# A change to a kernel

A Trainium2 kernel in raw Bass. Each change is traced through the code before it is run; then its result is given, and at the end why.

## The inputs

From the reference program:

~~~python
kernel_name = 'mk_macaron_d1_jaxref_r8_b66e17'
~~~

The reference program's inputs, by name, type and shape:

~~~text
L0_attn_x: float32 [4, 512, 128]
L0_attn_ln1_g: float32 [128]
L0_attn_ln1_b: float32 [128]
L0_attn_wq: float32 [128, 128]
L0_attn_wk: float32 [128, 128]
L0_attn_wv: float32 [128, 128]
L0_attn_wo: float32 [128, 128]
L0_attn_ln2_g: float32 [128]
L0_attn_ln2_b: float32 [128]
L0_attn_w1: float32 [128, 512]
L0_attn_w2: float32 [512, 128]
L0_ffn_router_W: float32 [128, 8]
L0_ffn_router_b: float32 [8]
L0_ffn_W1: float32 [8, 128, 512]
L0_ffn_b1: float32 [8, 512]
L0_ffn_W2: float32 [8, 512, 128]
L0_ffn_b2: float32 [8, 128]
~~~

## The kernel

This version passes the check below. Parts that the changes do not touch are left out, as marked.

~~~python
import numpy as np
import concourse.bass as bass
from concourse import mybir
from contextlib import ExitStack
P = 128
D = 128
B = 4
S = 512
TOK = B * S
T = TOK // P
GT = S // P
NG = T // GT
NE = 8
F = 512
FC = F // P
H = 16
DH = D // H
LEVELS = 256
HALF = LEVELS // 2
NT = (TOK + NE * (P - 1)) // P
RING = 4
AHEAD = RING + 2
EPS = 1e-5
MAGIC = 1.5 * 2.0 ** 23
QBASE = 2.0 ** 23
W1_AT, W2_AT, B1_AT, B2_AT, EW = 0, F, F + FC * D, F + FC * D + FC, F + FC * D + FC + D
def bc(ap, shape):
    return ap.broadcast_to(list(shape))
def macaron_kernel(nc, x_d, g1_d, b1_d, wq_d, wk_d, wv_d, wo_d, g2_d, b2_d, w1_d, w2_d,
                   rw_d, rb_d, ew1_d, eb1_d, ew2_d, eb2_d, out_d):
    f32, bf16 = mybir.dt.float32, mybir.dt.bfloat16
    i16, i32, u32 = mybir.dt.int16, mybir.dt.int32, mybir.dt.uint32
    ALU, ACT, AX = mybir.AluOpType, mybir.ActivationFunctionType, mybir.AxisListType.X
    x_v = x_d.rearrange("b (t p) d -> p (b t) d", p=P)
    out_v = out_d.rearrange("b (t p) d -> p (b t) d", p=P)
    xn_scr = nc.dram_tensor("xn_scratch", [TOK, D], f32, kind="Internal").ap()
    y_scr = nc.dram_tensor("y_scratch", [TOK + NT * P, D], f32, kind="Internal").ap()
# ... lines 38 to 40 left out
    with ctx:
        def sb(name, shape, dt=f32):
            return ctx.enter_context(nc.sbuf_tensor(name, shape, dt))
        def sem(name):
            return ctx.enter_context(nc.semaphore(name))
# ... lines 46 to 57 left out
        rw = sb("rw", [D, NE])
        rb = sb("rb", [P, NE])
# ... lines 60 to 62 left out
        ident = sb("ident", [P, P])
        ones_bf = sb("ones_bf", [P, P], bf16)
        before = sb("before", [P, P], bf16)
        bmask = sb("bmask", [P, H, DH])
        hmask = sb("hmask", [P, H])
        prefer = sb("prefer", [P, NE])
        ltE = sb("ltE", [P, NE, NE])
        rowid = sb("rowid", [P, P], bf16)
        tileid = sb("tileid", [P, NT])
        tokbase = sb("tokbase", [P, T], bf16)
        pcol = sb("pcol", [P, 1])
        padrow = sb("padrow", [P, NT])
        mhalf = sb("mhalf", [P, GT, 2])
        xnT = sb("xnT", [D, T, P])
        lg = sb("lg", [P, T, NE])
        lmax = sb("lmax", [P, T])
        ex = sb("ex", [P, T, NE])
        key = sb("key", [P, T, NE])
        kmax = sb("kmax", [P, T])
        oh = sb("oh", [P, T, NE], bf16)
# ... lines 83 to 85 left out
        cnt = sb("cnt", [P, NE])
        cm = sb("cm", [P, NE, NE])
        sx = sb("sx", [P, NE])
        send = sb("send", [P, NE])
        ek_c = sb("ek_c", [P, NT, NE])
        eidf = sb("eidf", [P, NT])
        eid = sb("eid", [P, NT], i32)
        v3 = sb("v3", [P, T, NE])
        pos = sb("pos", [P, T])
        qf = sb("qf", [P, T])
        rf = sb("rf", [P, T])
        empty = sb("empty", [P, NT])
        inq = sb("inq", [P, T, NT], bf16)
        inqt = sb("inqt", [P, T, NT], bf16)
        inqp = sb("inqp", [P, T, NT], bf16)
        inr = sb("inr", [P, T, P], bf16)
        srcu = sb("srcu", [P, NT], u32)
        dstu = sb("dstu", [P, NT], u32)
        Xg = sb("Xg", [P, RING, D])
        ewc = sb("ewc", [P, RING, EW])
        xT = sb("xT", [D, RING, P])
        hT = sb("hT", [P, RING, F])
# ... lines 108 to 127 left out
        bank = [ctx.enter_context(nc.psum_tensor(f"bank{i}", [P, 512], f32)) for i in range(8)]
# ... lines 129 to 133 left out
        const_ready = sem("const_ready")
        pool_chain = sem("pool_chain")
        dve_chain = sem("dve_chain")
        ebias_ready = sem("ebias_ready")
        eb1_T = sem("eb1_T")
        stats_ready = sem("stats_ready")
        rstd_ready = sem("rstd_ready")
# ... lines 141 to 144 left out
        logits_ps = sem("logits_ps")
        lg_ready = sem("lg_ready")
        ex_ready = sem("ex_ready")
        oh_ready = sem("oh_ready")
        rank_ps = sem("rank_ps")
        eid_ready = sem("eid_ready")
        inq_ready = sem("inq_ready")
        inr_ready = sem("inr_ready")
        src_ps = sem("src_ps")
        src_ready = sem("src_ready")
        dst_ready = sem("dst_ready")
        g_in = [sem(f"g_in{u}") for u in range(RING)]
        ewc_in = [sem(f"ewc_in{u}") for u in range(RING)]
        xg_T = sem("xg_T")
        xT_ready = sem("xT_ready")
# ... lines 160 to 162 left out
        y_ready = sem("y_ready")
        y_scattered = sem("y_scattered")
        yg_in = [sem(f"yg_in{g}") for g in range(NG)]
# ... lines 166 to 195 left out
        res_ready = sem("res_ready")
        out_ready = sem("out_ready")
        out_done = sem("out_done")
        LN = ([("m0", g) for g in range(NG)] + [("a", 0), ("a", 1)]
              + [k for b in range(B) for k in [("l", b - 1)] * (b >= 1) + [("a", b + 2)] * (b + 2 < B)]
              + [("l", B - 1)] + [("m1", g) for g in range(NG)])
        LN_AT = {k: i + 1 for i, k in enumerate(LN)}
        slots = [len(range(u, NT, RING)) for u in range(RING)]
        LOOPS = (NT - 3) // RING
        class Tile:
            def __init__(self, i, n):
                self.slot, self.round = n % RING, i + n // RING
                self.k, self.parity = i * RING + n, n % 2
        def expert_tiles(eng, step, loops=LOOPS):
            with eng.Fori(0, loops) as i:
                for n in range(RING):
                    step(i, n)
            for k in range(loops * RING, NT):
                step(loops, k - loops * RING)
        def left(i, n):
            return not isinstance(i, int) or i * RING + n < NT
        def xn_bank(m, g):
            return 1 if m else g % 2
        block = ctx.enter_context(nc.Block())
        @block.sync
        def _(sp):
            for g in range(NG):
                sp.dma_start(x[:, g * GT:(g + 1) * GT, :], x_v[:, g * GT:(g + 1) * GT, :]).then_inc(x_in[g], 16)
            sp.dma_start(rw[:, :], rw_d).then_inc(rw_in, 16)
            sp.dma_start(rb[:, :], rb_d.unsqueeze(0).broadcast_to([P, NE])).then_inc(rw_in, 16)
            sp.dma_start(eb1r[:, :], eb1_d.rearrange("e (c p) -> (e c) p", p=P)).then_inc(eb_in, 16)
            sp.dma_start(ew[:, :, B2_AT:EW], eb2_d.unsqueeze(0).broadcast_to([P, NE, D])).then_inc(ew_in, 16)
            sp.dma_start(ew[:, :, W1_AT:W1_AT + F], ew1_d.rearrange("e p f -> p e f")).then_inc(ew_in, 16)
            for e in range(NE):
                sp.dma_start(ew[:, e, W2_AT:B1_AT].rearrange("p (c d) -> p c d", d=D),
                             ew2_d[e, :, :].rearrange("(c p) d -> p c d", p=P)).then_inc(ew_in, 16)
            for dst, src in ((wq[:, :], wq_d), (wkv[:, 0:D], wk_d), (wkv[:, D:2 * D], wv_d), (wo[:, :], wo_d),
                             (w1[:, :], w1_d), (w2[:, :, :], w2_d.rearrange("(c p) d -> p c d", p=P))):
                sp.dma_start(dst, src).then_inc(w_in, 16)
            for j, v in enumerate((g1_d, b1_d, g2_d, b2_d)):
                sp.dma_start(gb[:, j:j + 1], v.rearrange("(d a) -> d a", a=1)).then_inc(w_in, 16)
            for m in range(2):
                for g in range(NG):
                    sp.wait_ge(xn_ready, m * NG + g + 1)
                    sp.dma_start(xn_scr_v[:, g * GT:(g + 1) * GT, :],
                                 xn[:, g * GT:(g + 1) * GT, :]).then_inc(xn_stored, 16)
                def load_weights(i, n):
                    t = Tile(i, n)
                    e = sp.value_load(eid[0:1, bass.ds(t.k, 1)], min_val=0, max_val=NE - 1)
                    sp.dma_start(ewc[:, t.slot, :], ew[:, bass.ds(e, 1), :].squeeze(1)).then_inc(ewc_in[t.slot], 16)
                sp.wait_ge(eid_ready, m + 1)
                if m == 0:
                    sp.wait_ge(ew_in, 16 * (2 + NE))
                    sp.wait_ge(ebias_ready, 1)
                for n in range(RING):
                    load_weights(0, n)
                def step(i, n):
                    t = Tile(i, n)
                    sp.wait_ge(y_ready, m * NT + 1 + t.k)
                    load_weights(i, n + RING)
                with sp.Fori(0, LOOPS - 1) as i:
                    for n in range(RING):
                        step(i, n)
                for k in range((LOOPS - 1) * RING, NT - RING):
                    step(LOOPS - 1, k - (LOOPS - 1) * RING)
                sp.wait_ge(y_scattered, 16 * NT * (m + 1))
                for g in range(NG):
                    sp.dma_start(Yg[:, g * GT:(g + 1) * GT, :],
                                 y_scr_v[:, g * GT:(g + 1) * GT, :]).then_inc(yg_in[g], 16)
            for g in range(NG):
                sp.wait_ge(out_ready, g + 1)
                sp.dma_start(out_v[:, g * GT:(g + 1) * GT, :], x[:, g * GT:(g + 1) * GT, :]).then_inc(out_done, 16)
            sp.wait_ge(out_done, 16 * NG)
        @block.gpsimd
        def _(pool):
            chain = [0]
            def link(ins):
                chain[0] += 1
                ins.then_inc(pool_chain, 1)
                pool.wait_ge(pool_chain, chain[0])
            g = nc.gpsimd
            g.memset(ident[:, :], 0.0).then_inc(pool_chain, 1)
            g.memset(ones_bf[:, :], 1.0).then_inc(pool_chain, 1)
            g.memset(bmask[:, :, :], 1.0).then_inc(pool_chain, 1)
# ... lines 280 to 287 left out
            def normaliser(at):
# ... lines 289 to 294 left out
                chain[0] += 2
                pool.wait_ge(pool_chain, chain[0])
                wide = 2 if kind == "a" else 1
                g.tensor_tensor(out=rstd[:, n * GT:(n + 1) * GT, 0:wide], in0=vin[:, a, :, 0:wide],
                                in1=mhalf[:, :, 0:wide], op=ALU.pow).then_inc(rstd_ready, 1)
            pool.wait_ge(const_ready, 2)
            for at in range(NG):
                normaliser(at)
            g.affine_select(out=before[:, :], in_=before[:, :], compare_op=ALU.is_gt, fill=0.0, base=0,
                            pattern=[[1, P]], channel_multiplier=-1).then_inc(const_ready, 1)
            g.affine_select(out=ltE[:, :, :], in_=ltE[:, :, :], compare_op=ALU.is_gt, fill=0.0, base=0,
                            pattern=[[1, NE], [-1, NE]], channel_multiplier=0).then_inc(const_ready, 1)
            g.iota(prefer[:, :], [[-1, NE]], base=NE, channel_multiplier=0,
                   allow_small_or_imprecise_dtypes=True).then_inc(const_ready, 1)
            g.iota(rowid[:, :], [[1, P]], base=0, channel_multiplier=0,
                   allow_small_or_imprecise_dtypes=True).then_inc(const_ready, 1)
            g.iota(tileid[:, :], [[1, NT]], base=0, channel_multiplier=0,
                   allow_small_or_imprecise_dtypes=True).then_inc(const_ready, 1)
            g.iota(tokbase[:, :], [[P, T]], base=0, channel_multiplier=0,
                   allow_small_or_imprecise_dtypes=True).then_inc(const_ready, 1)
            g.iota(pcol[:, :], [[0, 1]], base=1, channel_multiplier=1,
                   allow_small_or_imprecise_dtypes=True).then_inc(const_ready, 1)
            g.iota(padrow[:, :], [[P, NT]], base=TOK + 1, channel_multiplier=1,
                   allow_small_or_imprecise_dtypes=True).then_inc(const_ready, 1)
            for m_, pat in ((bmask[:, :, :], [[-DH, H], [0, DH]]), (hmask[:, :], [[-DH, H]])):
                link(g.affine_select(out=m_, in_=m_, compare_op=ALU.is_ge, fill=0.0, base=0,
                                     pattern=pat, channel_multiplier=1))
                g.affine_select(out=m_, in_=m_, compare_op=ALU.is_ge, fill=0.0, base=DH - 1,
                                pattern=[[-s_, n_] for s_, n_ in pat], channel_multiplier=-1).then_inc(const_ready, 1)
            g.memset(gelu_bias[:, :], -0.1 * HALF).then_inc(const_ready, 1)
            g.memset(vx[:, :, :, D:D + 1], 1.0).then_inc(ones_ready, 1)
            def move_rows(m):
                def gather(k):
                    if k >= RING:
                        pool.wait_ge(xg_T, m * NT + k - RING + 1)
                    g.indirect_dma_start(out=Xg[:, k % RING, :], out_offset=None, in_=xn_scr,
                                         in_offset=bass.IndirectOffsetOnAxis(ap=srcu[:, k:k + 1], axis=0)
                                         ).then_inc(g_in[k % RING], 16)
                def scatter(k):
                    pool.wait_ge(y_ready, m * NT + k + 1)
                    g.indirect_dma_start(out=y_scr, out_offset=bass.IndirectOffsetOnAxis(ap=dstu[:, k:k + 1], axis=0),
                                         in_=ysb[:, k, :], in_offset=None).then_inc(y_scattered, 16)
                pool.wait_ge(xn_stored, 16 * NG * (m + 1))
                pool.wait_ge(src_ready, m + 1)
                for k in range(AHEAD):
                    gather(k)
                pool.wait_ge(dst_ready, m + 1)
                for k in range(NT):
                    scatter(k)
                    if k + AHEAD < NT:
                        gather(k + AHEAD)
            def attention_input(b):
                normaliser(LN_AT["a", b] - 1)
                pool.wait_ge(rstd_ready, LN_AT["a", b])
                for j in range(GT):
                    t = b * GT + j
# ... lines 351 to 353 left out
            def residuals(b):
                pool.wait_ge(h2_ready, b + 1)
                g.tensor_tensor(out=xi[:, b * GT:(b + 1) * GT, :], in0=xi[:, b * GT:(b + 1) * GT, :],
                                in1=x[:, b * GT:(b + 1) * GT, :], op=ALU.add).then_inc(res_ready, 1)
# ... lines 358 to 370 left out
        def _(act):
            A = nc.scalar.activation
            def take_xn(m, g):
                act.wait_ge(xnT_ps, m * NG + g + 1)
                A(xnT[:, g * GT:(g + 1) * GT, :], bank[xn_bank(m, g)][:, :], ACT.Copy).then_inc(xnT_ready, 1)
            def exponentials(m):
                act.wait_ge(lg_ready, NG * (m + 1))
                A(ex[:, :, :], lg[:, :, :], ACT.Exp).then_inc(ex_ready, 1)
            def experts(m):
                def step(i, n):
                    t = Tile(i, n)
                    act.wait_ge(h_ps, m * NT + 1 + t.k)
                    for c in range(FC):
                        last = A(hT[:, t.slot, c * P:(c + 1) * P], bank[2 + t.parity][:, c * P:(c + 1) * P],
                                 ACT.Relu, bias=ewc[:, t.slot, B1_AT + c:B1_AT + c + 1])
                    last.then_inc(hT_ready, 1)
                expert_tiles(act, step)
# ... lines 388 to 390 left out
            experts(0)
            act.wait_ge(w_in, 16 * 10)
            act.wait_ge(ones_ready, 1)
            def norm1(b):
                act.wait_ge(h1T_ps, b + 1)
                A(h1T[:, b % 2, :], bank[0][:, :], ACT.Identity, scale=gb[:, 0:1], bias=gb[:, 1:2]
                  ).then_inc(h1T_ready, 1)
# ... lines 398 to 404 left out
            def take_q(b):
                s = b % 2
                act.wait_ge(q_ps, b + 1)
                A(eq[:, s, :], bank[2][:, :], ACT.Exp)
                A(rq[:, s, :], bank[2][:, :], ACT.Relu).then_inc(q_out, 1)
# ... lines 410 to 420 left out
            def norm2(b):
                act.wait_ge(h2T_ps, b + 1)
                A(h1T[:, b % 2, :], bank[0][:, :], ACT.Identity, scale=gb[:, 2:3], bias=gb[:, 3:4]
                  ).then_inc(h2T_ready, 1)
            def lookup(b):
                for c in range(FC):
                    act.wait_ge(qb_ready, b * FC + c + 1)
                    level = qb[:, c, :].bitcast(i16).rearrange("p (n two) -> p n two", two=2)[:, :, 0]
                    A(actT[:, b % 2, c, :], level, ACT.Gelu_apprx_tanh, scale=0.1,
                      bias=gelu_bias[:, 0:1]).then_inc(act_ready, 1)
# ... lines 431 to 443 left out
        @block.tensor
        def _(pe):
            mm = nc.tensor.matmul
            pe.wait_ge(eb_in, 16)
            pe.wait_ge(const_ready, 2)
            nc.tensor.transpose(bank[7][:, 0:NE * FC], eb1r[:, :], ident[0:NE * FC, 0:NE * FC]).then_inc(eb1_T, 1)
            pe.wait_ge(rw_in, 32)
            def turn_xn(m, g):
                pe.wait_ge(xn_ready, m * NG + g + 1)
                if g >= 2 - m:
                    pe.wait_ge(xnT_ready, m * NG + g - 1 + m)
                for j in range(GT):
                    last = nc.tensor.transpose(bank[xn_bank(m, g)][:, j * P:(j + 1) * P], xn[:, g * GT + j, :],
                                               ident[:, :])
                last.then_inc(xnT_ps, 1)
            def logits(m, g):
                pe.wait_ge(xnT_ready, m * NG + g + 1)
                if m * NG + g >= 1:
                    pe.wait_ge(lg_ready, m * NG + g)
                for j in range(GT):
                    last = mm(bank[5][:, j * NE:(j + 1) * NE], xnT[:, g * GT + j, :], rw[:, :], start=True, stop=True)
                last.then_inc(logits_ps, 1)
            def ranks(m):
                R = bank[3]
                pe.wait_ge(oh_ready, NG * (m + 1))
                pe.wait_ge(const_ready, 13)
                def spread(t):
                    n = T - t
                    return bc(oh[:, t, :].unsqueeze(1), [P, n, NE])
                mm(R[:, NE:(T + 1) * NE], ones_bf[:, :], spread(0), start=True, stop=False, skip_group_check=True)
                mm(R[:, 0:NE], before[:, :], oh[:, 0, :], start=False, stop=False, skip_group_check=True)
                mm(R[:, NE:T * NE], before[:, :], oh[:, 1:T, :], start=False, stop=False, skip_group_check=True)
                for t in range(1, T):
                    last = mm(R[:, (t + 1) * NE:(T + 1) * NE], ones_bf[:, :], spread(t),
                              start=False, stop=t == T - 1, skip_group_check=True)
                last.then_inc(rank_ps, 1)
            def sources(m):
                pe.wait_ge(inq_ready, m + 1)
                for t in range(T):
                    pe.wait_ge(inr_ready, m * T + t + 1)
                    mm(bank[4][:, 0:NT], inr[:, t, :], inqt[:, t, :], start=t == 0, stop=False)
                    last = mm(bank[4][:, 0:NT], inr[:, t, :], inqp[:, t, :], start=False, stop=t == T - 1)
                last.then_inc(src_ps, 1)
            def experts(m):
                def turn(i, n):
                    t = Tile(i, n)
                    pe.wait_ge(g_in[t.slot], 16 * (m * slots[t.slot] + 1 + t.round))
                    nc.tensor.transpose(bank[t.parity][:, 0:P], Xg[:, t.slot, :], ident[:, :]).then_inc(xg_T, 1)
                def up(i, n):
                    t = Tile(i, n)
                    pe.wait_ge(ewc_in[t.slot], 16 * (m * slots[t.slot] + 1 + t.round))
                    pe.wait_ge(xT_ready, m * NT + 1 + t.k)
                    for c in range(FC):
                        last = mm(bank[2 + t.parity][:, c * P:(c + 1) * P], ewc[:, t.slot, c * P:(c + 1) * P],
                                  xT[:, t.slot, :], start=True, stop=True)
                    last.then_inc(h_ps, 1)
                def down(i, n):
                    t = Tile(i, n)
                    pe.wait_ge(hT_ready, m * NT + 1 + t.k)
                    if not left(i, n + 1):
                        pe.wait_ge(y_ready, m * NT + t.k - 1)
                    for c in range(FC):
                        last = mm(bank[4 + t.parity][:, 0:D], hT[:, t.slot, c * P:(c + 1) * P],
                                  ewc[:, t.slot, W2_AT + c * D:W2_AT + (c + 1) * D], start=c == 0, stop=c == FC - 1)
                    last.then_inc(y_ps, 1)
                turn(0, 0)
                turn(0, 1)
                up(0, 0)
                def step(i, n):
                    if left(i, n + 2):
                        turn(i, n + 2)
                    if left(i, n + 1):
                        up(i, n + 1)
                    down(i, n)
                expert_tiles(pe, step)
# ... lines 519 to 521 left out
                    turn_xn(0, g + 1)
                logits(0, g)
            ranks(0)
            sources(0)
            experts(0)
            pe.wait_ge(w_in, 16 * 10)
            def turn1(b):
                pe.wait_ge(h1_ready, b + 1)
                for j in range(GT):
                    last = nc.tensor.transpose(bank[0][:, j * P:(j + 1) * P], h1[:, b % 2, j, :], ident[:, :])
                last.then_inc(h1T_ps, 1)
# ... lines 533 to 541 left out
            def queries(b):
                if b >= 1:
                    pe.wait_ge(q_out, b)
                mm(bank[2][:, :], wq[:, :], h1T[:, b % 2, :], start=True, stop=True).then_inc(q_ps, 1)
            def sum_kv(b):
                s = b % 2
                pe.wait_ge(phik_ready, b + 1)
                pe.wait_ge(v_out, b + 1)
                for j in range(GT):
                    last = mm(bank[5][:, 0:D + 1], phik[:, s, j, :], vx[:, s, j, :], start=j == 0, stop=j == GT - 1)
                last.then_inc(kvsum_ps, 1)
# ... lines 553 to 562 left out
            def turn_att(b):
                pe.wait_ge(att_ready, b + 1)
                for j in range(GT):
                    last = nc.tensor.transpose(bank[1][:, j * P:(j + 1) * P], att[:, b % 2, j, :], ident[:, :])
                last.then_inc(attT_ps, 1)
            def project(b):
                pe.wait_ge(attT_ready, b + 1)
                for j in range(GT):
                    last = mm(bank[6][:, j * P:(j + 1) * P], attT[:, b % 2, j * P:(j + 1) * P], wo[:, :],
                              start=True, stop=True)
                last.then_inc(wo_ps, 1)
# ... lines 574 to 622 left out
            turn_xn(1, NG - 1)
            logits(1, NG - 1)
            ranks(1)
            sources(1)
            experts(1)
        @block.vector
        def _(dve):
            chain = [0]
            v = nc.vector
            def link(ins):
                chain[0] += 1
                ins.then_inc(dve_chain, 1)
                dve.wait_ge(dve_chain, chain[0])
            def statistics(kind, n, src):
                for j in range(GT):
                    last = v.bn_stats(stat[:, j, :], src[:, n * GT + j, :])
                link(last)
                for j in range(GT):
                    last = v.bn_aggr(mv[:, n * GT + j, :], stat[:, j, :])
                last.then_inc(stats_ready, 1)
                dve.wait_ge(stats_ready, LN_AT[kind, n])
            def normalise(dst, src, n, which=0):
                for j in range(GT):
                    t = n * GT + j
                    last = v.tensor_scalar(dst(j), src[:, t, :], mv[:, t, 0:1], rstd[:, t, which:which + 1],
                                           ALU.subtract, ALU.mult)
                return last
            def pick(m, g):
                ts = slice(g * GT, (g + 1) * GT)
                dve.wait_ge(logits_ps, m * NG + g + 1)
                link(v.tensor_tensor(out=lg[:, ts, :], in0=bank[5][:, 0:GT * NE].rearrange("p (t e) -> p t e", e=NE),
                                     in1=bc(rb[:, :].unsqueeze(1), [P, GT, NE]), op=ALU.add))
                link(v.tensor_reduce(lmax[:, ts], lg[:, ts, :], AX, ALU.max))
                v.tensor_tensor(out=lg[:, ts, :], in0=lg[:, ts, :], in1=bc(lmax[:, ts].unsqueeze(2), [P, GT, NE]),
                                op=ALU.subtract).then_inc(lg_ready, 1)
                dve.wait_ge(lg_ready, m * NG + g + 1)
                if m == 0 and g == 0:
                    dve.wait_ge(const_ready, 13)
                link(v.scalar_tensor_tensor(out=key[:, ts, :], in0=lg[:, ts, :], scalar=0.0,
                                            in1=bc(prefer[:, :].unsqueeze(1), [P, GT, NE]),
                                            op0=ALU.is_ge, op1=ALU.mult))
                link(v.tensor_reduce(kmax[:, ts], key[:, ts, :], AX, ALU.max))
                v.tensor_tensor(out=oh[:, ts, :], in0=key[:, ts, :], in1=bc(kmax[:, ts].unsqueeze(2), [P, GT, NE]),
                                op=ALU.is_equal).then_inc(oh_ready, 1)
            def gates(m):
                dve.wait_ge(ex_ready, m + 1)
                link(v.tensor_reduce(psum_e[:, :], ex[:, :, :], AX, ALU.add))
                link(v.reciprocal(gate[:, :], psum_e[:, :]))
                link(v.tensor_scalar(gate[:, :], gate[:, :], 0.5, None, ALU.mult))
            def route(m):
                dve.wait_ge(oh_ready, NG * (m + 1))
                dve.wait_ge(rank_ps, m + 1)
                R = bank[3]
                link(v.tensor_scalar(ncnt[:, :], R[:, T * NE:(T + 1) * NE], 1.0 / P, (P - 1.0) / P - 0.498046875,
                                     ALU.mult, ALU.add))
                link(v.tensor_scalar(cnt[:, :], ncnt[:, :], MAGIC, MAGIC, ALU.add, ALU.subtract))
                link(v.tensor_tensor(out=cm[:, :, :], in0=bc(cnt[:, :].unsqueeze(1), [P, NE, NE]), in1=ltE[:, :, :],
                                     op=ALU.mult))
                link(v.tensor_reduce(sx[:, :], cm[:, :, :], AX, ALU.add))
                link(v.tensor_tensor(out=send[:, :], in0=sx[:, :], in1=cnt[:, :], op=ALU.add))
                link(v.scalar_tensor_tensor(out=v3[:, :, :], in0=bc(sx[:, :].unsqueeze(1), [P, T, NE]), scalar=float(P),
                                            in1=R[:, 0:T * NE].rearrange("p (t e) -> p t e", e=NE),
                                            op0=ALU.mult, op1=ALU.add))
                link(v.tensor_tensor(out=v3[:, :, :], in0=v3[:, :, :], in1=oh[:, :, :], op=ALU.mult))
                link(v.tensor_reduce(pos[:, :], v3[:, :, :], AX, ALU.add))
                link(v.tensor_scalar(qf[:, :], pos[:, :], 1.0 / P, -0.498046875, ALU.mult, ALU.add))
                link(v.tensor_scalar(qf[:, :], qf[:, :], MAGIC, MAGIC, ALU.add, ALU.subtract))
                link(v.scalar_tensor_tensor(out=rf[:, :], in0=qf[:, :], scalar=-float(P), in1=pos[:, :],
                                            op0=ALU.mult, op1=ALU.add))
                link(v.tensor_tensor(out=inq[:, :, :], in0=bc(tileid[:, :].unsqueeze(1), [P, T, NT]),
                                     in1=bc(qf[:, :].unsqueeze(2), [P, T, NT]), op=ALU.is_equal))
                v.tensor_tensor(out=inqt[:, :, :], in0=inq[:, :, :], in1=bc(tokbase[:, :].unsqueeze(2), [P, T, NT]),
                                op=ALU.mult)
                v.tensor_scalar(inqp[:, :, :], inq[:, :, :], pcol[:, 0:1], None, ALU.mult).then_inc(inq_ready, 1)
                for t in range(T):
                    v.tensor_scalar(inr[:, t, :], rowid[:, :], rf[:, t:t + 1], None, ALU.is_equal).then_inc(inr_ready, 1)
                link(v.tensor_tensor(out=ek_c[:, :, :], in0=bc(tileid[:, :].unsqueeze(2), [P, NT, NE]),
                                     in1=bc(send[:, :].unsqueeze(1), [P, NT, NE]), op=ALU.is_ge))
                link(v.tensor_reduce(eidf[:, :], ek_c[:, :, :], AX, ALU.add))
                v.tensor_scalar(eid[:, :], eidf[:, :], NE - 1.0, None, ALU.min).then_inc(eid_ready, 1)
                dve.wait_ge(src_ps, m + 1)
                M = bank[4][:, 0:NT]
                v.tensor_scalar(srcu[:, :], M, 1.0, 0.0, ALU.subtract, ALU.max).then_inc(src_ready, 1)
                link(v.scalar_tensor_tensor(out=empty[:, :], in0=M, scalar=0.0, in1=padrow[:, :],
                                            op0=ALU.is_equal, op1=ALU.mult))
                v.scalar_tensor_tensor(out=dstu[:, :], in0=M, scalar=1.0, in1=empty[:, :],
                                       op0=ALU.subtract, op1=ALU.add).then_inc(dst_ready, 1)
                gates(m)
            def experts(m):
                def take_x(i, n):
                    t = Tile(i, n)
                    dve.wait_ge(xg_T, m * NT + 1 + t.k)
                    v.tensor_copy(xT[:, t.slot, :], bank[t.parity][:, 0:P]).then_inc(xT_ready, 1)
                def take_y(i, n):
                    t = Tile(i, n)
                    dve.wait_ge(y_ps, m * NT + 1 + t.k)
                    v.tensor_tensor(out=ysb[:, bass.ds(t.k, 1), :].squeeze(1), in0=bank[4 + t.parity][:, 0:D],
                                    in1=ewc[:, t.slot, B2_AT:EW], op=ALU.add).then_inc(y_ready, 1)
                take_x(0, 0)
                take_x(0, 1)
                def step(i, n):
                    if left(i, n + 2):
                        take_x(i, n + 2)
                    take_y(i, n)
                expert_tiles(dve, step)
            def combine(m, g):
                dve.wait_ge(yg_in[g], 16 * (m + 1))
                for t in range(g * GT, (g + 1) * GT):
                    last = v.scalar_tensor_tensor(out=x[:, t, :], in0=Yg[:, t, :], scalar=gate[:, t:t + 1],
                                                  in1=x[:, t, :], op0=ALU.mult, op1=ALU.add)
                return last
            for g in range(NG):
                dve.wait_ge(x_in[g], 16)
                statistics("m0", g, x)
            def renormalise(m, g):
                dve.wait_ge(rstd_ready, LN_AT[f"m{m}", g])
                normalise(lambda j: xn[:, g * GT + j, :], x, g).then_inc(xn_ready, 1)
            for g in range(NG):
                renormalise(0, g)
            dve.wait_ge(eb1_T, 1)
            v.tensor_copy(ew[:, :, B1_AT:B2_AT], bank[7][:, 0:NE * FC].rearrange("p (e c) -> p e c", c=FC)
                          ).then_inc(ebias_ready, 1)
            for g in range(NG):
                pick(0, g)
            route(0)
            experts(0)
            def begin(b):
                link(combine(0, b))
                statistics("a", b, x)
            def norm1(b):
                dve.wait_ge(rstd_ready, LN_AT["a", b])
                normalise(lambda j: h1[:, b % 2, j, :], x, b, 1).then_inc(h1_ready, 1)
            def phi(dst, e, r, done):
                v.scalar_tensor_tensor(out=dst, in0=e, scalar=1.0, in1=r, op0=ALU.min, op1=ALU.add).then_inc(done, 1)
            def phi_k(b):
                s = b % 2
                dve.wait_ge(k_out, b + 1)
                phi(phik[:, s, :, :], ek[:, s, :, :], rk[:, s, :, :], phik_ready)
            def phi_q(b):
                s = b % 2
                dve.wait_ge(q_out, b + 1)
                phi(phiq[:, s, :], eq[:, s, :], rq[:, s, :], phiq_ready)
# ... lines 765 to 786 left out
            def residual(b):
                dve.wait_ge(wo_ps, b + 1)
                dve.wait_ge(xi_ready, b + 1)
                xb = xi[:, b * GT:(b + 1) * GT, :]
                v.tensor_tensor(out=xb, in0=bank[6][:, :].rearrange("p (t d) -> p t d", d=D), in1=xb, op=ALU.add
                                ).then_inc(x2_ready, 1)
            def begin2(b):
                dve.wait_ge(x2_ready, b + 1)
                statistics("l", b, xi)
# ... lines 796 to 816 left out
            def norm2(b):
                dve.wait_ge(rstd_ready, LN_AT["l", b])
                normalise(lambda j: h1[:, b % 2, j, :], xi, b).then_inc(h2_ready, 1)
# ... lines 820 to 856 left out
_INS = ['L0_attn_x', 'L0_attn_ln1_g', 'L0_attn_ln1_b', 'L0_attn_wq', 'L0_attn_wk', 'L0_attn_wv', 'L0_attn_wo',
        'L0_attn_ln2_g', 'L0_attn_ln2_b', 'L0_attn_w1', 'L0_attn_w2', 'L0_ffn_router_W', 'L0_ffn_router_b',
        'L0_ffn_W1', 'L0_ffn_b1', 'L0_ffn_W2', 'L0_ffn_b2']
_OUTS = [((B, S, D), 'float32')]
def kernel(**inputs):
# ... lines 862 to 867 left out
    for name in _INS:
        a = _np.ascontiguousarray(inputs[name])
        arrays[f"in_{name}_dram"] = a
        args.append(nc.dram_tensor(f"in_{name}_dram", a.shape, _mybir.dt.from_np(a.dtype), kind="ExternalInput").ap())
    for i, (shape, dtype) in enumerate(_OUTS):
        dt = _mybir.dt.from_np(_np.dtype(dtype))
        args.append(nc.dram_tensor(f"out_{i}_dram", shape, dt, kind="ExternalOutput").ap())
# ... lines 875 to 879 left out
~~~

## The check

Each version is built for the chip and then run in the instruction-level simulator with its race detector on. The run must end, and the outputs must be finite and agree with the reference within bounds. A version can fail by a data race, a semaphore race, a deadlock, NaN or inf, wrong values, a read of memory that it has not written, or a refusal by the build. The simulator fills memory that was never written with NaN and refuses most reads of bytes that still belong to an earlier tile.

## Change 1, to the kernel above

~~~diff
--- before.py
+++ after.py
@@ -18,8 +18,10 @@
 LEVELS = 256
 HALF = LEVELS // 2
 NT = (TOK + NE * (P - 1)) // P
+UNROLL = 8
 RING = 4
-AHEAD = RING + 2
+AHEAD = UNROLL + 2
+WARM_START, WARM_ROUTE, WARM_GATHER, WARM_STEP = 14, 16, 14, 6
 EPS = 1e-5
 MAGIC = 1.5 * 2.0 ** 23
 QBASE = 2.0 ** 23
@@ -28,7 +30,7 @@
     return ap.broadcast_to(list(shape))
 def macaron_kernel(nc, x_d, g1_d, b1_d, wq_d, wk_d, wv_d, wo_d, g2_d, b2_d, w1_d, w2_d,
                    rw_d, rb_d, ew1_d, eb1_d, ew2_d, eb2_d, out_d):
-    f32, bf16 = mybir.dt.float32, mybir.dt.bfloat16
+    f32, bf16, f16 = mybir.dt.float32, mybir.dt.bfloat16, mybir.dt.float16
     i16, i32, u32 = mybir.dt.int16, mybir.dt.int32, mybir.dt.uint32
     ALU, ACT, AX = mybir.AluOpType, mybir.ActivationFunctionType, mybir.AxisListType.X
     x_v = x_d.rearrange("b (t p) d -> p (b t) d", p=P)
@@ -67,10 +69,9 @@
         hmask = sb("hmask", [P, H])
         prefer = sb("prefer", [P, NE])
         ltE = sb("ltE", [P, NE, NE])
-        rowid = sb("rowid", [P, P], bf16)
+        rowid = sb("rowid", [P, P], f16)
         tileid = sb("tileid", [P, NT])
-        tokbase = sb("tokbase", [P, T], bf16)
-        pcol = sb("pcol", [P, 1])
+        token1 = sb("token1", [P, T])
         padrow = sb("padrow", [P, NT])
         mhalf = sb("mhalf", [P, GT, 2])
         xnT = sb("xnT", [D, T, P])
@@ -95,13 +96,11 @@
         qf = sb("qf", [P, T])
         rf = sb("rf", [P, T])
         empty = sb("empty", [P, NT])
-        inq = sb("inq", [P, T, NT], bf16)
-        inqt = sb("inqt", [P, T, NT], bf16)
-        inqp = sb("inqp", [P, T, NT], bf16)
-        inr = sb("inr", [P, T, P], bf16)
+        inq = sb("inq", [P, T, NT], f16)
+        inr = sb("inr", [P, T, P], f16)
         srcu = sb("srcu", [P, NT], u32)
         dstu = sb("dstu", [P, NT], u32)
-        Xg = sb("Xg", [P, RING, D])
+        Xg = sb("Xg", [P, UNROLL, D])
         ewc = sb("ewc", [P, RING, EW])
         xT = sb("xT", [D, RING, P])
         hT = sb("hT", [P, RING, F])
@@ -153,7 +152,7 @@
         src_ps = sem("src_ps")
         src_ready = sem("src_ready")
         dst_ready = sem("dst_ready")
-        g_in = [sem(f"g_in{u}") for u in range(RING)]
+        g_in = [sem(f"g_in{u}") for u in range(UNROLL)]
         ewc_in = [sem(f"ewc_in{u}") for u in range(RING)]
         xg_T = sem("xg_T")
         xT_ready = sem("xT_ready")
@@ -196,26 +195,34 @@
         res_ready = sem("res_ready")
         out_ready = sem("out_ready")
         out_done = sem("out_done")
+        PICKS = [[(0, 2), (2, 2)], [(g, 1) for g in range(NG)]]
+        def picks(m, g=NG - 1):
+            return m * len(PICKS[0]) + 1 + [first + n > g for first, n in PICKS[m]].index(True)
         LN = ([("m0", g) for g in range(NG)] + [("a", 0), ("a", 1)]
               + [k for b in range(B) for k in [("l", b - 1)] * (b >= 1) + [("a", b + 2)] * (b + 2 < B)]
               + [("l", B - 1)] + [("m1", g) for g in range(NG)])
         LN_AT = {k: i + 1 for i, k in enumerate(LN)}
-        slots = [len(range(u, NT, RING)) for u in range(RING)]
-        LOOPS = (NT - 3) // RING
+        LOOPS = (NT - 3) // UNROLL
+        def uses(slot, ring):
+            return len(range(slot, NT, ring))
         class Tile:
             def __init__(self, i, n):
-                self.slot, self.round = n % RING, i + n // RING
-                self.k, self.parity = i * RING + n, n % 2
-        def expert_tiles(eng, step, loops=LOOPS):
+                self.k, self.parity = i * UNROLL + n, n % 2
+                self.rows, self.rows_round = n % UNROLL, i + n // UNROLL
+                self.slot, self.round = n % RING, i * (UNROLL // RING) + n // RING
+        def expert_tiles(eng, step, tiles=NT):
+            loops = min(LOOPS, tiles // UNROLL)
             with eng.Fori(0, loops) as i:
-                for n in range(RING):
+                for n in range(UNROLL):
                     step(i, n)
-            for k in range(loops * RING, NT):
-                step(loops, k - loops * RING)
+            for k in range(loops * UNROLL, tiles):
+                step(loops, k - loops * UNROLL)
         def left(i, n):
-            return not isinstance(i, int) or i * RING + n < NT
+            return not isinstance(i, int) or i * UNROLL + n < NT
         def xn_bank(m, g):
             return 1 if m else g % 2
+        def logits_bank(m, g):
+            return 5 if m or g < 2 else 6
         block = ctx.enter_context(nc.Block())
         @block.sync
         def _(sp):
@@ -253,11 +260,7 @@
                     t = Tile(i, n)
                     sp.wait_ge(y_ready, m * NT + 1 + t.k)
                     load_weights(i, n + RING)
-                with sp.Fori(0, LOOPS - 1) as i:
-                    for n in range(RING):
-                        step(i, n)
-                for k in range((LOOPS - 1) * RING, NT - RING):
-                    step(LOOPS - 1, k - (LOOPS - 1) * RING)
+                expert_tiles(sp, step, NT - RING)
                 sp.wait_ge(y_scattered, 16 * NT * (m + 1))
                 for g in range(NG):
                     sp.dma_start(Yg[:, g * GT:(g + 1) * GT, :],
@@ -310,9 +313,7 @@
                    allow_small_or_imprecise_dtypes=True).then_inc(const_ready, 1)
             g.iota(tileid[:, :], [[1, NT]], base=0, channel_multiplier=0,
                    allow_small_or_imprecise_dtypes=True).then_inc(const_ready, 1)
-            g.iota(tokbase[:, :], [[P, T]], base=0, channel_multiplier=0,
-                   allow_small_or_imprecise_dtypes=True).then_inc(const_ready, 1)
-            g.iota(pcol[:, :], [[0, 1]], base=1, channel_multiplier=1,
+            g.iota(token1[:, :], [[P, T]], base=1, channel_multiplier=1,
                    allow_small_or_imprecise_dtypes=True).then_inc(const_ready, 1)
             g.iota(padrow[:, :], [[P, NT]], base=TOK + 1, channel_multiplier=1,
                    allow_small_or_imprecise_dtypes=True).then_inc(const_ready, 1)
@@ -325,11 +326,11 @@
             g.memset(vx[:, :, :, D:D + 1], 1.0).then_inc(ones_ready, 1)
             def move_rows(m):
                 def gather(k):
-                    if k >= RING:
-                        pool.wait_ge(xg_T, m * NT + k - RING + 1)
-                    g.indirect_dma_start(out=Xg[:, k % RING, :], out_offset=None, in_=xn_scr,
+                    if k >= UNROLL:
+                        pool.wait_ge(xg_T, m * NT + k - UNROLL + 1)
+                    g.indirect_dma_start(out=Xg[:, k % UNROLL, :], out_offset=None, in_=xn_scr,
                                          in_offset=bass.IndirectOffsetOnAxis(ap=srcu[:, k:k + 1], axis=0)
-                                         ).then_inc(g_in[k % RING], 16)
+                                         ).then_inc(g_in[k % UNROLL], 16)
                 def scatter(k):
                     pool.wait_ge(y_ready, m * NT + k + 1)
                     g.indirect_dma_start(out=y_scr, out_offset=bass.IndirectOffsetOnAxis(ap=dstu[:, k:k + 1], axis=0),
@@ -374,7 +375,7 @@
                 act.wait_ge(xnT_ps, m * NG + g + 1)
                 A(xnT[:, g * GT:(g + 1) * GT, :], bank[xn_bank(m, g)][:, :], ACT.Copy).then_inc(xnT_ready, 1)
             def exponentials(m):
-                act.wait_ge(lg_ready, NG * (m + 1))
+                act.wait_ge(lg_ready, picks(m))
                 A(ex[:, :, :], lg[:, :, :], ACT.Exp).then_inc(ex_ready, 1)
             def experts(m):
                 def step(i, n):
@@ -444,8 +445,12 @@
         @block.tensor
         def _(pe):
             mm = nc.tensor.matmul
+            def keep_warm(n):
+                for _ in range(n):
+                    mm(bank[2][:, :], ones_bf[:, :], bc(ones_bf[:, :].unsqueeze(1), [P, 4, P]), start=True, stop=True)
+            pe.wait_ge(const_ready, 2)
+            keep_warm(WARM_START)
             pe.wait_ge(eb_in, 16)
-            pe.wait_ge(const_ready, 2)
             nc.tensor.transpose(bank[7][:, 0:NE * FC], eb1r[:, :], ident[0:NE * FC, 0:NE * FC]).then_inc(eb1_T, 1)
             pe.wait_ge(rw_in, 32)
             def turn_xn(m, g):
@@ -458,15 +463,16 @@
                 last.then_inc(xnT_ps, 1)
             def logits(m, g):
                 pe.wait_ge(xnT_ready, m * NG + g + 1)
-                if m * NG + g >= 1:
-                    pe.wait_ge(lg_ready, m * NG + g)
-                for j in range(GT):
-                    last = mm(bank[5][:, j * NE:(j + 1) * NE], xnT[:, g * GT + j, :], rw[:, :], start=True, stop=True)
+                if m == 1 and g >= 1:
+                    pe.wait_ge(lg_ready, picks(m, g - 1))
+                at = 0 if m else g % 2 * GT
+                for j in range(GT):
+                    last = mm(bank[logits_bank(m, g)][:, (at + j) * NE:(at + j + 1) * NE], xnT[:, g * GT + j, :], rw[:, :], start=True, stop=True)
                 last.then_inc(logits_ps, 1)
             def ranks(m):
                 R = bank[3]
-                pe.wait_ge(oh_ready, NG * (m + 1))
-                pe.wait_ge(const_ready, 13)
+                pe.wait_ge(oh_ready, picks(m))
+                pe.wait_ge(const_ready, 12)
                 def spread(t):
                     n = T - t
                     return bc(oh[:, t, :].unsqueeze(1), [P, n, NE])
@@ -481,17 +487,16 @@
                 pe.wait_ge(inq_ready, m + 1)
                 for t in range(T):
                     pe.wait_ge(inr_ready, m * T + t + 1)
-                    mm(bank[4][:, 0:NT], inr[:, t, :], inqt[:, t, :], start=t == 0, stop=False)
-                    last = mm(bank[4][:, 0:NT], inr[:, t, :], inqp[:, t, :], start=False, stop=t == T - 1)
+                    last = mm(bank[4][:, 0:NT], inr[:, t, :], inq[:, t, :], start=t == 0, stop=t == T - 1)
                 last.then_inc(src_ps, 1)
             def experts(m):
                 def turn(i, n):
                     t = Tile(i, n)
-                    pe.wait_ge(g_in[t.slot], 16 * (m * slots[t.slot] + 1 + t.round))
-                    nc.tensor.transpose(bank[t.parity][:, 0:P], Xg[:, t.slot, :], ident[:, :]).then_inc(xg_T, 1)
+                    pe.wait_ge(g_in[t.rows], 16 * (m * uses(t.rows, UNROLL) + 1 + t.rows_round))
+                    nc.tensor.transpose(bank[t.parity][:, 0:P], Xg[:, t.rows, :], ident[:, :]).then_inc(xg_T, 1)
                 def up(i, n):
                     t = Tile(i, n)
-                    pe.wait_ge(ewc_in[t.slot], 16 * (m * slots[t.slot] + 1 + t.round))
+                    pe.wait_ge(ewc_in[t.slot], 16 * (m * uses(t.slot, RING) + 1 + t.round))
                     pe.wait_ge(xT_ready, m * NT + 1 + t.k)
                     for c in range(FC):
                         last = mm(bank[2 + t.parity][:, c * P:(c + 1) * P], ewc[:, t.slot, c * P:(c + 1) * P],
@@ -522,9 +527,24 @@
                     turn_xn(0, g + 1)
                 logits(0, g)
             ranks(0)
+            keep_warm(WARM_ROUTE)
             sources(0)
+            keep_warm(WARM_GATHER)
             experts(0)
             pe.wait_ge(w_in, 16 * 10)
+            keep_warm(WARM_STEP)
+            pe.wait_ge(y_ready, NT)
+            keep_warm(WARM_STEP)
+            pe.wait_ge(y_scattered, 16 * NT)
+            keep_warm(WARM_STEP)
+            pe.wait_ge(yg_in[0], 16)
+            keep_warm(WARM_STEP)
+            pe.wait_ge(yg_in[NG - 1], 16)
+            keep_warm(WARM_STEP)
+            pe.wait_ge(stats_ready, LN_AT["a", 0])
+            keep_warm(WARM_STEP)
+            pe.wait_ge(rstd_ready, LN_AT["a", 0])
+            keep_warm(WARM_STEP // 2)
             def turn1(b):
                 pe.wait_ge(h1_ready, b + 1)
                 for j in range(GT):
@@ -623,7 +643,9 @@
             turn_xn(1, NG - 1)
             logits(1, NG - 1)
             ranks(1)
+            keep_warm(WARM_ROUTE)
             sources(1)
+            keep_warm(WARM_GATHER)
             experts(1)
         @block.vector
         def _(dve):
@@ -633,6 +655,10 @@
                 chain[0] += 1
                 ins.then_inc(dve_chain, 1)
                 dve.wait_ge(dve_chain, chain[0])
+            def later(ins):
+                chain[0] += 1
+                ins.then_inc(dve_chain, 1)
+                return chain[0]
             def statistics(kind, n, src):
                 for j in range(GT):
                     last = v.bn_stats(stat[:, j, :], src[:, n * GT + j, :])
@@ -647,22 +673,23 @@
                     last = v.tensor_scalar(dst(j), src[:, t, :], mv[:, t, 0:1], rstd[:, t, which:which + 1],
                                            ALU.subtract, ALU.mult)
                 return last
-            def pick(m, g):
-                ts = slice(g * GT, (g + 1) * GT)
-                dve.wait_ge(logits_ps, m * NG + g + 1)
-                link(v.tensor_tensor(out=lg[:, ts, :], in0=bank[5][:, 0:GT * NE].rearrange("p (t e) -> p t e", e=NE),
-                                     in1=bc(rb[:, :].unsqueeze(1), [P, GT, NE]), op=ALU.add))
+            def pick(m, g, n=1):
+                ts, nt = slice(g * GT, (g + n) * GT), n * GT
+                dve.wait_ge(logits_ps, m * NG + g + n)
+                link(v.tensor_tensor(out=lg[:, ts, :],
+                                     in0=bank[logits_bank(m, g)][:, 0:nt * NE].rearrange("p (t e) -> p t e", e=NE),
+                                     in1=bc(rb[:, :].unsqueeze(1), [P, nt, NE]), op=ALU.add))
                 link(v.tensor_reduce(lmax[:, ts], lg[:, ts, :], AX, ALU.max))
-                v.tensor_tensor(out=lg[:, ts, :], in0=lg[:, ts, :], in1=bc(lmax[:, ts].unsqueeze(2), [P, GT, NE]),
+                v.tensor_tensor(out=lg[:, ts, :], in0=lg[:, ts, :], in1=bc(lmax[:, ts].unsqueeze(2), [P, nt, NE]),
                                 op=ALU.subtract).then_inc(lg_ready, 1)
-                dve.wait_ge(lg_ready, m * NG + g + 1)
+                dve.wait_ge(lg_ready, picks(m, g))
                 if m == 0 and g == 0:
-                    dve.wait_ge(const_ready, 13)
+                    dve.wait_ge(const_ready, 12)
                 link(v.scalar_tensor_tensor(out=key[:, ts, :], in0=lg[:, ts, :], scalar=0.0,
-                                            in1=bc(prefer[:, :].unsqueeze(1), [P, GT, NE]),
+                                            in1=bc(prefer[:, :].unsqueeze(1), [P, nt, NE]),
                                             op0=ALU.is_ge, op1=ALU.mult))
                 link(v.tensor_reduce(kmax[:, ts], key[:, ts, :], AX, ALU.max))
-                v.tensor_tensor(out=oh[:, ts, :], in0=key[:, ts, :], in1=bc(kmax[:, ts].unsqueeze(2), [P, GT, NE]),
+                v.tensor_tensor(out=oh[:, ts, :], in0=key[:, ts, :], in1=bc(kmax[:, ts].unsqueeze(2), [P, nt, NE]),
                                 op=ALU.is_equal).then_inc(oh_ready, 1)
             def gates(m):
                 dve.wait_ge(ex_ready, m + 1)
@@ -670,7 +697,7 @@
                 link(v.reciprocal(gate[:, :], psum_e[:, :]))
                 link(v.tensor_scalar(gate[:, :], gate[:, :], 0.5, None, ALU.mult))
             def route(m):
-                dve.wait_ge(oh_ready, NG * (m + 1))
+                dve.wait_ge(oh_ready, picks(m))
                 dve.wait_ge(rank_ps, m + 1)
                 R = bank[3]
                 link(v.tensor_scalar(ncnt[:, :], R[:, T * NE:(T + 1) * NE], 1.0 / P, (P - 1.0) / P - 0.498046875,
@@ -679,27 +706,31 @@
                 link(v.tensor_tensor(out=cm[:, :, :], in0=bc(cnt[:, :].unsqueeze(1), [P, NE, NE]), in1=ltE[:, :, :],
                                      op=ALU.mult))
                 link(v.tensor_reduce(sx[:, :], cm[:, :, :], AX, ALU.add))
-                link(v.tensor_tensor(out=send[:, :], in0=sx[:, :], in1=cnt[:, :], op=ALU.add))
-                link(v.scalar_tensor_tensor(out=v3[:, :, :], in0=bc(sx[:, :].unsqueeze(1), [P, T, NE]), scalar=float(P),
-                                            in1=R[:, 0:T * NE].rearrange("p (t e) -> p t e", e=NE),
-                                            op0=ALU.mult, op1=ALU.add))
-                link(v.tensor_tensor(out=v3[:, :, :], in0=v3[:, :, :], in1=oh[:, :, :], op=ALU.mult))
-                link(v.tensor_reduce(pos[:, :], v3[:, :, :], AX, ALU.add))
+                send_done = later(v.tensor_tensor(out=send[:, :], in0=sx[:, :], in1=cnt[:, :], op=ALU.add))
+                v3_done = later(v.scalar_tensor_tensor(
+                    out=v3[:, :, :], in0=bc(sx[:, :].unsqueeze(1), [P, T, NE]), scalar=float(P),
+                    in1=R[:, 0:T * NE].rearrange("p (t e) -> p t e", e=NE), op0=ALU.mult, op1=ALU.add))
+                dve.wait_ge(dve_chain, send_done)
+                ek_done = later(v.tensor_tensor(out=ek_c[:, :, :], in0=bc(tileid[:, :].unsqueeze(2), [P, NT, NE]),
+                                                in1=bc(send[:, :].unsqueeze(1), [P, NT, NE]), op=ALU.is_ge))
+                dve.wait_ge(dve_chain, v3_done)
+                v3_done = later(v.tensor_tensor(out=v3[:, :, :], in0=v3[:, :, :], in1=oh[:, :, :], op=ALU.mult))
+                dve.wait_ge(dve_chain, ek_done)
+                eid_done = later(v.tensor_reduce(eidf[:, :], ek_c[:, :, :], AX, ALU.add))
+                dve.wait_ge(dve_chain, v3_done)
+                pos_done = later(v.tensor_reduce(pos[:, :], v3[:, :, :], AX, ALU.add))
+                dve.wait_ge(dve_chain, eid_done)
+                v.tensor_scalar(eid[:, :], eidf[:, :], NE - 1.0, None, ALU.min).then_inc(eid_ready, 1)
+                dve.wait_ge(dve_chain, pos_done)
                 link(v.tensor_scalar(qf[:, :], pos[:, :], 1.0 / P, -0.498046875, ALU.mult, ALU.add))
                 link(v.tensor_scalar(qf[:, :], qf[:, :], MAGIC, MAGIC, ALU.add, ALU.subtract))
                 link(v.scalar_tensor_tensor(out=rf[:, :], in0=qf[:, :], scalar=-float(P), in1=pos[:, :],
                                             op0=ALU.mult, op1=ALU.add))
-                link(v.tensor_tensor(out=inq[:, :, :], in0=bc(tileid[:, :].unsqueeze(1), [P, T, NT]),
-                                     in1=bc(qf[:, :].unsqueeze(2), [P, T, NT]), op=ALU.is_equal))
-                v.tensor_tensor(out=inqt[:, :, :], in0=inq[:, :, :], in1=bc(tokbase[:, :].unsqueeze(2), [P, T, NT]),
-                                op=ALU.mult)
-                v.tensor_scalar(inqp[:, :, :], inq[:, :, :], pcol[:, 0:1], None, ALU.mult).then_inc(inq_ready, 1)
+                v.tensor_tensor(out=inq[:, :, :], in0=bc(tileid[:, :].unsqueeze(1), [P, T, NT]),
+                                in1=bc(qf[:, :].unsqueeze(2), [P, T, NT]), op=ALU.is_equal).then_inc(inq_ready, 1)
                 for t in range(T):
-                    v.tensor_scalar(inr[:, t, :], rowid[:, :], rf[:, t:t + 1], None, ALU.is_equal).then_inc(inr_ready, 1)
-                link(v.tensor_tensor(out=ek_c[:, :, :], in0=bc(tileid[:, :].unsqueeze(2), [P, NT, NE]),
-                                     in1=bc(send[:, :].unsqueeze(1), [P, NT, NE]), op=ALU.is_ge))
-                link(v.tensor_reduce(eidf[:, :], ek_c[:, :, :], AX, ALU.add))
-                v.tensor_scalar(eid[:, :], eidf[:, :], NE - 1.0, None, ALU.min).then_inc(eid_ready, 1)
+                    v.tensor_scalar(inr[:, t, :], rowid[:, :], rf[:, t:t + 1], token1[:, t:t + 1],
+                                    ALU.is_equal, ALU.mult).then_inc(inr_ready, 1)
                 dve.wait_ge(src_ps, m + 1)
                 M = bank[4][:, 0:NT]
                 v.tensor_scalar(srcu[:, :], M, 1.0, 0.0, ALU.subtract, ALU.max).then_inc(src_ready, 1)
@@ -731,19 +762,23 @@
                     last = v.scalar_tensor_tensor(out=x[:, t, :], in0=Yg[:, t, :], scalar=gate[:, t:t + 1],
                                                   in1=x[:, t, :], op0=ALU.mult, op1=ALU.add)
                 return last
-            for g in range(NG):
+            def begin0(g):
                 dve.wait_ge(x_in[g], 16)
                 statistics("m0", g, x)
             def renormalise(m, g):
                 dve.wait_ge(rstd_ready, LN_AT[f"m{m}", g])
                 normalise(lambda j: xn[:, g * GT + j, :], x, g).then_inc(xn_ready, 1)
-            for g in range(NG):
+            for g in range(3):
+                begin0(g)
+            renormalise(0, 0)
+            begin0(3)
+            for g in range(1, NG):
                 renormalise(0, g)
             dve.wait_ge(eb1_T, 1)
             v.tensor_copy(ew[:, :, B1_AT:B2_AT], bank[7][:, 0:NE * FC].rearrange("p (e c) -> p e c", c=FC)
                           ).then_inc(ebias_ready, 1)
-            for g in range(NG):
-                pick(0, g)
+            for g, n in PICKS[0]:
+                pick(0, g, n)
             route(0)
             experts(0)
             def begin(b):
~~~

### Trace

**Step 1. Hunks in order.**
- Constants: `UNROLL = 8`, `AHEAD = 10`, warm counts, `f16`.
- `rowid` becomes f16. `token1 [P, T]` f32 replaces `tokbase` and `pcol`. `inqt` and `inqp` go. `inq` and `inr` become f16.
- `Xg` has 8 slots, and `g_in` has 8 semaphores.
- `PICKS`, `picks`, `uses`, `Tile`, `expert_tiles`, `left` and `logits_bank` are new or rewritten.
- SP's weight loop goes through `expert_tiles(sp, step, NT - RING)`.
- Pool: one iota fewer, and gathers over 8 slots.
- ACT: `exponentials` waits `picks(m)`.
- PE: `keep_warm` into bank 2, logits in banks 5 and 6, one matmul per `t` in `sources`, new waits after `experts(0)`.
- DVE: `later`, `pick` with width `n`, `route` reordered, `inr` scaled by `token1`, `begin0` reordered.

**Step 2. Tile arithmetic.** TOK = 2048 gives T = 16 and NT = 3064 // 128 = 23. LOOPS = 20 // 8 = 2. For PE, ACT and DVE the loop covers tiles 0–15 and the tail is `step(2, 0..6)`, tiles 16–22. Inside the loop `left` is always true, and the largest index reached is 15 + 2 = 17, which exists. In the tail, i = 2 is an int, so n + 2 = 7 gives 23 and `left` stops it.

For SP, tiles = 19 and loops = min(2, 2) = 2, then k = 16..18. `load_weights(i, n + 4)` covers 4..19 in the loop and 20..22 in the tail. With 0..3 up front, every tile is loaded once.

**Step 3. Slots and rounds.** Tile 17 reached as (1, 9): rows = 1, rows_round = 1 + 1 = 2, slot = 1, round = 2 + 2 = 4. By hand, 17 // 8 = 2 and 17 // 4 = 4, so both agree. Tile 22 as (2, 6): rows 6 round 2, slot 2 round 5. For m = 1 the bases are `uses(7, 8)` = 2 (tiles 7 and 15), 3 for other rows, `uses(3, 4)` = 5 and 6 for other slots. These equal the number of DMAs per semaphore. Parity is n % 2 with i * 8 even, so the banks alternate as before.

**Step 4. Gathers against `Xg` reuse and deadlock.** Does the run-up of 10 gathers block? `gather(8)` waits `xg_T` 1 and `gather(9)` waits 2. PE's `turn(0, 0)` and `turn(0, 1)` need only gathers 0 and 1. Later `gather(k + 10)` needs `xg_T` k + 3, the turn of tile k + 2. It follows `scatter(k)`, which waits for y of tile k, and PE issues `turn(i, n + 2)` before `down(i, n)`. No cycle. Slot reuse waits for the transpose that waited for the previous DMA on that semaphore, so two increments never share one `g_in` in flight. This matches the Trainium skill's DMA page, which wants one semaphore per in-flight slot.

**Step 5. SP weights.** `wait_ge(y_ready, m * NT + 1 + t.k)` precedes overwriting slot n % 4. `take_y(k)` is the last reader of that slot, after `down(k)` and ACT. `eid_ready` now fires earlier in `route`, but SP still waits `ew_in` and `ebias_ready`, and in round 1 it has already passed `y_scattered`. Nothing old is still being read. The loop unrolls eight `value_load`s instead of four; the register budget is not shown.

**Step 6. `const_ready`.** Visible increments after the change: before, ltE, prefer, rowid, tileid, token1, padrow = 7; bmask and hmask make 9; gelu_bias 10. The old count was 11 visible, and with the two of the left-out setup that is 13. Now 12, which matches both edited waits. The wait of 12 covers `token1` before `route`.

**Step 7. Logits banks.** For m = 0: g = 0 fills bank 5 columns 0–31, g = 1 fills 32–63; g = 2 and 3 do the same in bank 6. Does removing the `lg_ready` waits let PE write a bank DVE reads? `pick(0, 0, 2)` waits `logits_ps` 2, after which no logits write goes to bank 5 in this round; `pick(0, 2, 2)` waits 4. Each matmul is a complete start/stop group, so cleared written-bits harm nothing.

For m = 1, `picks(1, g)` = 3 + g. `logits(1, 1)` waits 3, the subtraction of pick(1, 0), which is after the bank read. `logits(1, 0)` loses a wait on round 0; that reader finished long before, through PE's route and expert waits. `exponentials` and `ranks` wait 2, then 6: two plus four picks.

**Step 8. `route`.** Let sx end at chain value c. send = c+1, v3 = c+2, ek = c+3, the masked v3 = c+4, eidf = c+5, pos = c+6. Waits: ek waits c+1, the mask waits c+2, eidf waits c+3, pos waits c+4, eid waits c+5, qf waits c+6. Each consumer waits on its own producer's value. Could a later increment satisfy a wait early? All come from VectorE, whose queue the Trainium skill's PSUM page calls strict FIFO, and the values rise in issue order. The later `link` calls continue from the same counter. This closes.

**Step 9. Token numbers in f16.** `token1` = 1 + p + 128t, at most 2048. f16 holds every integer to 2048, so the top token survives. `rowid` to 127 and `inq` 0/1 are exact. The matmul sums one nonzero product per (row, tile) into fp32 PSUM, giving token + 1, or 0 for padding, as the two-part form did. Both pointer scalars of the `inr` instruction, `rf` and `token1`, are fp32, as the Trainium skill's VectorE page requires them to share a dtype. `inq_ready` is now on the `inq` write itself, and PE waits for it.

**Step 10. `keep_warm` and bank 2.** The moving operand is [P, 4, P], 512 columns, one bank; `spread` already feeds a 3-D operand to a 2-D output. Collisions?
- Start, WARM_ROUTE and WARM_GATHER in round 0: nobody has read bank 2 yet.
- After `experts(0)`: tile 22 has parity 0, so ACT reads bank 2 for it. `down(22)` waited `hT_ready` 23, so those reads have ended.
- Round 1: `ranks(1)` waited for all picks, which follow the last batch's attention; `take_q(3)` signals `q_out`, which `phi_q` awaits on DVE before those picks. Other bank-2 readers, if any, are in left-out lines.

**Step 11. `ones_bf` read early.** Is it written by `const_ready` 2? Its memset is second on Pool and increments `pool_chain`; the two `const_ready` increments come from the left-out setup after it, on the same queue. Whether they wait on `pool_chain` past it is left out. The ident fill in that setup needs its own memset waited for, which makes coverage likely, though not shown.

**Step 12. New PE waits.** `y_ready` 23, `y_scattered` 368, `yg_in[0]`, `yg_in[3]`, `stats_ready` 5, `rstd_ready` 5: produced by DVE, Pool and SP after the expert phase. `turn1(0)` already needs `h1_ready`, which depends on the same rstd. No printed producer needs PE in between.

**Step 13. Reordered statistics.** m0 order stays 0, 1, 2, 3. `renormalise(0, 0)` waits `rstd_ready` 1, which needs only the first statistics. It writes `xn` and does not touch `stat`.

**Step 14. Space.** `Xg` adds 2048 bytes, and the two removed tables return 1472. Growth is small.

**Step 15. Weighing.** No fault was found in the printed lines. The riskiest new access is the early read of `ones_bf`, guarded by `pe.wait_ge(const_ready, 2)`; next is the write of bank 2 after `experts(0)`, closed by `pe.wait_ge(hT_ready, m * NT + 1 + t.k)`. The forecast is a pass, with the remaining doubt in the left-out Pool setup.

Verdict before the run: it passes the check (chance of passing: 81 in 100).

### Result

The version passed the check.

## Why change 1 passed

A near version failed with a semaphore race:

~~~text
SemaphoreRace: PE (I-1961) waits for semaphore $148 y_scattered >= 352, which can be met by Pool (I-947) (incremented it to 224), Pool (I-951) (incremented it to 240), Pool (I-955) (incremented it to 256), Pool (I-959) (incremented it to 272), Pool (I-963) (incremented it to 288), Pool (I-967) (incremented it to 304), Pool (I-971) (incremented it to 320), Pool (I-975) (incremented it to 336), Pool (I-979) (incremented it to 352) and also by Pool (I-951) (incremented it to 240), Pool (I-955) (incremented it to 256), Pool (I-959) (incremented it to 272), Pool (I-963) (incremented it to 288), Pool (I-967) (incremented it to 304), Pool (I-971) (incremented it to 320), Pool (I-975) (incremented i [cut]
~~~

From that version to this one:

~~~diff
--- before.py
+++ after.py
@@ -534,5 +534,5 @@
             pe.wait_ge(w_in, 16 * 10)
             keep_warm(WARM_STEP)
-            pe.wait_ge(y_scattered, 16 * (NT - 1))
+            pe.wait_ge(y_ready, NT)
             keep_warm(WARM_STEP)
             pe.wait_ge(y_scattered, 16 * NT)
~~~

The easiest place to break was the set of new PE waits around `keep_warm` after `experts(0)`. PE waits there on `y_scattered`, which `scatter` raises with `.then_inc(y_scattered, 16)`, one DMA per tile, all on one semaphore and with nothing ordering one DMA's completion against the next.

The near version waited for `16 * (NT - 1)`, which is 16 * 22 = 352, while all 23 scatters of the round can have been issued. The message says that value can be met by different sets of Pool increments, so passing it does not say which scatters have landed. The rule is the checker's, seen in the message; the Trainium skill's DMA page agrees that DMAs sharing a semaphore can fill each other's count.

The passing version replaces it with `pe.wait_ge(y_ready, NT)`. `y_ready` is raised by 1 by the `take_y` instructions on VectorE alone, whose queue is strict FIFO by the skill's PSUM page, and 23 is the full count for the round. The wait kept, `pe.wait_ge(y_scattered, 16 * NT)`, asks for 368, all 23 increments, and round 1's scatters cannot add before it: they need tiles that PE issues later. The other added DMA waits, on `yg_in[0]` and `yg_in[NG - 1]`, have one DMA per round on each semaphore.

The trace in hindsight. The forecast was right. Step 12 decided it, but thinly: it showed that the producers exist and need no PE work in between, and did not say why 368 on the shared `y_scattered` is sound, namely that it is the full count of the round. Step 4 applied the one-semaphore-per-DMA idea to `g_in` and did not carry it to `y_scattered`. Steps 6, 10 and 11 rested partly on left-out lines: the two setup increments of `const_ready`, other readers of bank 2, and the ordering of the `ones_bf` memset before `const_ready` 2. The pass settles those three in the simulator, along with the register doubt of step 5; on the chip they were not run.

To carry over. When a wait is added on a semaphore that several in-flight DMAs raise, check that every increment its value does not count is ordered after the wait or after the increments it counts, since otherwise the count does not say which DMAs have landed.
